# A change to a kernel

A Trainium2 kernel in raw Bass. Each change is traced through the code before it is run; then its result is given, and at the end why.

## The inputs

The reference program's inputs, by name, type and shape:

~~~text
x: float32 [3125, 64]
src: int32 [103125]
dst: int32 [103125]
edge_attr_64: float32 [103125, 64]
edge_attr_9: float32 [103125, 9]
L0_gnn_W_l: float32 [64, 64]
L0_gnn_b_l: float32 [64]
L0_gnn_W_r: float32 [64, 64]
L0_gnn_gamma: float32 [64]
L0_gnn_beta: float32 [64]
L1_gnn_W: float32 [64, 64]
L1_gnn_b: float32 [64]
L2_gnn_Wq: float32 [64, 128]
L2_gnn_Cqk: float32 [64, 9, 128]
L2_gnn_Cv: float32 [64, 9, 128]
L2_gnn_k_w1: float32 [64, 64]
L2_gnn_k_b1: float32 [64]
L2_gnn_k_w2: float32 [64, 128]
L2_gnn_k_b2: float32 [128]
L2_gnn_v_w1: float32 [64, 64]
L2_gnn_v_b1: float32 [64]
L2_gnn_v_w2: float32 [64, 128]
L2_gnn_v_b2: float32 [128]
L2_gnn_W_out: float32 [128, 64]
L2_gnn_W_self: float32 [64, 64]
L2_gnn_gamma: float32 [64]
L2_gnn_beta: float32 [64]
L3_gnn_W_msg: float32 [128, 64]
L3_gnn_b_msg: float32 [64]
L3_gnn_W_upd: float32 [128, 64]
L3_gnn_b_upd: float32 [64]
~~~

## The kernel

This version passes the check below. Parts that the changes do not touch are left out, as marked.

~~~python
from contextlib import ExitStack
import concourse.bass as bass
from concourse import mybir
F32 = mybir.dt.float32
F32R = mybir.dt.float32r
BF16 = mybir.dt.bfloat16
FP16 = mybir.dt.float16
I32 = mybir.dt.int32
ALU = mybir.AluOpType
ACT = mybir.ActivationFunctionType
AX_X = mybir.AxisListType.X
P = 128
D = 64
N = 3125
E = 103125
TG = 4
GE = TG * P
# ... lines 18 to 26 left out
KC = 5
# ... lines 28 to 30 left out
COLG = 32
# ... lines 32 to 57 left out
    def sem(self, name):
        handle = self.nc.alloc_semaphore(f"{self.name}_{name}")
        self.sems.append(handle)
        return handle
    def sb(self, name, shape, dt=F32):
        return self.ctx.enter_context(self.nc.sbuf_tensor(f"{self.name}_{name}", shape, dt))
# ... lines 64 to 73 left out
def split_rows(eng, step, pieces, rows, rest, first, last):
    eng.tensor_copy(pieces[:, :, 0:D], rows).then_inc(step, 1)
    eng.wait_ge(step, first + 1)
    eng.tensor_tensor(rest, rows, pieces[:, :, 0:D], ALU.subtract).then_inc(step, 1)
    eng.wait_ge(step, first + 2)
    eng.tensor_copy(pieces[:, :, D:2 * D], rest).then_inc(step, 1)
    eng.wait_ge(step, first + 3)
    eng.tensor_tensor(pieces[:, :, 3 * D:4 * D], rest, pieces[:, :, D:2 * D], ALU.subtract).then_inc(last, 1)
def setup(nc, dram, sb):
    with ExitStack() as ctx:
        ph = Phase(nc, ctx, "setup")
# ... lines 85 to 109 left out
        paths = {name: ph.sb(name, [P, KC - 1, HD]) for name in ("L2_Cqk", "L2_Cv")}
# ... lines 111 to 154 left out
        for rows in (slice(0, D), slice(D, P)):
# ... lines 156 to 163 left out
        for name, half in (("L2_Cqk", slice(0, D)), ("L2_Cv", slice(D, P))):
            loads.append((paths[name][:], dram[name][0:(KC - 1) * P, :].rearrange("(c p) o -> p c o", p=P)))
            loads.append((sb["L2_C_last"][half, :], dram[name][(KC - 1) * P:, :]))
# ... lines 167 to 182 left out
        def _(act):
# ... lines 184 to 190 left out
            nc.scalar.copy(sb["win_base"][0:1, :], turn_ps[0:1, 0:GK * P]).then_inc(copied, 1)
            act.wait_ge(turned, 2)
            for s in range(SLOTS):
                nc.scalar.copy(sb["lo_tab"][:, s, :], lo_ps[s][:].rearrange("p k g -> p (k g)")).then_inc(copied, 1)
            act.wait_ge(padded, 64)
        @block.gpsimd
        def _(pool):
# ... lines 198 to 209 left out
            pool.memset(sb["ident"][:], 0.0).then_inc(ident_zero, 1)
# ... lines 211 to 216 left out
            pool.affine_select(out=sb["ident"][:], in_=sb["ident"][:], compare_op=ALU.not_equal, fill=1.0,
# ... lines 218 to 227 left out
        def _(pe):
# ... lines 229 to 235 left out
            for k in range(GK):
                mm = nc.tensor.matmul(turn_ps[0:1, k * P:(k + 1) * P], win_base[:, k:k + 1], sb["ident"][:],
# ... lines 238 to 248 left out
            for s in range(SLOTS):
                for k in range(GK):
                    mm = nc.tensor.transpose(lo_ps[s][:, k, :], lo_f[:, k, s, :], sb["ident"][:])
# ... lines 252 to 254 left out
            for s in range(SLOTS):
                for k in range(GK):
                    mm = nc.tensor.transpose(key_ps[s][:, k, :], off[:, k, s, :], sb["ident"][:])
                mm.then_inc(turned, 1)
        @block.vector
        def _(dve):
# ... lines 261 to 328 left out
            dve.tensor_reduce(head[:], sb["ident"][:].rearrange("p (d h) -> p h d", h=H), AX_X, ALU.add).then_inc(headed, 1)
# ... lines 330 to 336 left out
            for k, name in enumerate(("L2_Cqk", "L2_Cv")):
# ... lines 338 to 350 left out
            for k in range(2):
                cols = slice(k * half, (k + 1) * half)
# ... lines 353 to 382 left out
def window_starts(nc, sb, group):
    last = min(group + LOADED, NG)
    return nc.values_load_multi_w_load_instructions(
        sb["win_base"][0:1, group:last], engines=[mybir.EngineType.DVE], min_val=0, max_val=(NWIN - 1) * W,
        skip_runtime_bounds_check_because="each base was clamped to the last window when it was made")[1]
def add_group(nc, dve, sums, group, bases, added, tables):
    i = group % CGR
    turns = len(tables)
    if group >= turns:
        dve.wait_ge(added, group - turns + 1)
    window = tables[group % turns][:, :, bass.ds(bases[group % LOADED], W)]
    return dve.tensor_tensor(window, window, sums[:, :, i * W:(i + 1) * W], ALU.add)
def count_and_sum(nc, dram, sb):
    with ExitStack() as ctx:
        ph = Phase(nc, ctx, "count")
# ... lines 398 to 405 left out
        bank = [ph.ps(f"bank{b}", [P, 512]) for b in range(4)]
# ... lines 407 to 434 left out
        def _(pe):
            def apply(j, hi):
                if hi == 0:
# ... lines 438 to 440 left out
                cols = sb["chunk"][j % KEPT][:, hi, :]
                nc.tensor.matmul(sums[j % 2][:, 0, 0:CCOL], sb["pieces"][:, hi, 0:2 * D], cols, start=(hi == 0),
                                 stop=(hi == HB - 1))
                mm = nc.tensor.matmul(sums[j % 2][:, 1, 0:CCOL], sb["pieces"][:, hi, 2 * D:4 * D], cols,
                                      start=(hi == 0), stop=(hi == HB - 1))
                if hi == HB - 1:
                    mm.then_inc(applied, 1)
            for g in range(NG):
# ... lines 449 to 452 left out
                for s in range(SLOTS):
                    mm = nc.tensor.matmul(bank[g % 4][:, 0:KEYS], lo_hot[g % RING][:, s, :], key_hot[g % RING][:, s, :],
# ... lines 455 to 458 left out
            for hi in range(HB):
                apply(CHUNKS - 1, hi)
        @block.scalar
        def _(act):
            def tally_of(j, hi):
                if hi == 0:
                    act.wait_ge(evacuated, CGR * (j + 1))
                n = HB * j + hi
                if n >= 4:
                    act.wait_ge(tallied, n - 3)
                nc.scalar.activation(junk[:, n % 4, :], sb["chunk"][j % KEPT][:, hi, :], ACT.Copy,
                                     accum_out=tally[:, hi, j:j + 1]).then_inc(tallied, 1)
            for g in range(NG):
# ... lines 472 to 477 left out
                nc.scalar.copy(sb["chunk"][j % KEPT][:, :, i * W:(i + 1) * W],
                               bank[g % 4][:, 0:KEYS].rearrange("p (h w) -> p h w", w=W)).then_inc(evacuated, 1)
                if j >= 1 and i < HB:
                    tally_of(j - 1, i)
            for hi in range(HB):
                tally_of(CHUNKS - 1, hi)
# ... lines 484 to 490 left out
def weighted_sum(nc, dram, sb):
    with ExitStack() as ctx:
        ph = Phase(nc, ctx, "sum1")
# ... lines 494 to 533 left out
        def _(pe):
            pe.wait_ge(pieces_done, 1)
            for j in range(CHUNKS):
# ... lines 537 to 539 left out
                for hi in range(HB):
                    cols = sb["chunk"][j % KEPT][:, hi, :]
                    nc.tensor.matmul(sums[j % 2][:, 0, 0:CCOL], sb["pieces"][:, hi, 0:2 * D], cols, start=(hi == 0),
                                     stop=(hi == HB - 1))
                    mm = nc.tensor.matmul(sums[j % 2][:, 1, 0:CCOL], sb["pieces"][:, hi, 2 * D:4 * D], cols,
                                          start=(hi == 0), stop=(hi == HB - 1))
# ... lines 546 to 561 left out
    mm = nc.tensor.matmul(ps[:, 0:whole * D], ones, t[:, a:a + whole, :].rearrange("p b d -> p (b d)"),
                          start=(k == 0), stop=False)
    if k == len(SPANS) - 1:
        mm = nc.tensor.matmul(ps[:, 0:D], ones[0:LAST, :], t[0:LAST, HB - 1, :], start=False, stop=True)
    return mm
class Norm:
    def __init__(self, nc, ph, sb):
        self.nc, self.sb = nc, sb
# ... lines 570 to 592 left out
    def batch_dve(self, h, sum_ps, sq_ps, gamma):
# ... lines 594 to 596 left out
        dve.tensor_reduce(f[:, 0, :], sum_ps[:, 0:width].rearrange("p (b d) -> p d b", d=D), AX_X, ALU.add
# ... lines 598 to 642 left out
def layer0(nc, sb):
    with ExitStack() as ctx:
        ph = Phase(nc, ctx, "layer0")
# ... lines 646 to 651 left out
        sum_ps, sq_ps = ph.ps("sum_ps", [P, 512]), ph.ps("sq_ps", [P, 512])
# ... lines 653 to 655 left out
        def _(pe):
            for k, (a, b) in enumerate(SPANS):
                for i in range(b - a):
                    cols = slice((a + i) * P, (a + i + 1) * P)
# ... lines 660 to 671 left out
                if k >= 1:
                    norm.batch_sums(h, sum_ps, k - 1)
            norm.batch_sums(h, sum_ps, len(SPANS) - 1)
            norm.batch_square_sums(sq_ps)
        @block.vector
        def _(dve):
# ... lines 678 to 689 left out
            norm.batch_dve(h, sum_ps, sq_ps, sb["L0_gamma"][:])
# ... lines 691 to 704 left out
def turn_and_project(nc, sb, x, ready, weight, turned, evicted, made, x_ps, y_ps, freed):
# ... lines 706 to 714 left out
    for q, (a, b) in enumerate(QUADS):
# ... lines 716 to 719 left out
        for i in range(b - a):
            mm = nc.tensor.transpose(x_ps[q % 2][0:D, i * P:(i + 1) * P], x[:, a + i, :], sb["ident"][:])
# ... lines 722 to 725 left out
def layer1(nc, dram, sb):
    with ExitStack() as ctx:
        ph = Phase(nc, ctx, "layer1")
# ... lines 729 to 739 left out
        def _(pe):
            for k, (a, b) in enumerate(SPANS):
                pe.wait_ge(merged, k + 1)
                for i in range(b - a):
                    cols = slice((a + i) * P, (a + i + 1) * P)
# ... lines 745 to 750 left out
        def _(dve):
            for k, (a, b) in enumerate(SPANS):
                cols = slice(a * P, b * P)
# ... lines 754 to 770 left out
        def _(act):
            norm.layer_act(x)
            for q, (a, b) in enumerate(QUADS):
                act.wait_ge(turned, q + 1)
                nc.scalar.copy(sb["x_t"][:, a * P:b * P], x_ps[q % 2][0:D, 0:(b - a) * P]).then_inc(evicted, 1)
# ... lines 776 to 784 left out
def layer2(nc, dram, sb):
    with ExitStack() as ctx:
        ph = Phase(nc, ctx, "layer2")
# ... lines 788 to 801 left out
        sum_ps = ph.ps("sum_ps", [P, 512])
# ... lines 803 to 807 left out
        def _(pe):
# ... lines 809 to 812 left out
            def turn(q):
# ... lines 814 to 816 left out
                for i in range(b - a):
                    mm = nc.tensor.transpose(row_ps[q % 2][:, i * P:(i + 1) * P], acc[:, (a + i) * P:(a + i + 1) * P],
                                             sb["ident"][:])
                mm.then_inc(acc_turned, 1)
            def back(q):
# ... lines 822 to 825 left out
                for i in range(b - a):
                    mm = nc.tensor.transpose(back_ps[q % 2][:, i * P:(i + 1) * P], weighted[q % 2][:, i, :],
                                             sb["ident"][:])
# ... lines 829 to 842 left out
            for q in range(len(QUADS) + 1):
                if q < len(QUADS):
                    back(q)
# ... lines 846 to 850 left out
            for k in range(len(SPANS)):
                mm = column_sums(nc, sb["ones"][:], h, sum_ps, k)
# ... lines 853 to 856 left out
        def _(dve):
# ... lines 858 to 864 left out
            dve.tensor_scalar(flat, den_ps[:, 0:HB * H], H / COLG, 1e-16, ALU.mult, ALU.add).then_inc(shifted, 1)
# ... lines 866 to 883 left out
            norm.batch_dve(h, sum_ps, den_ps, sb["L2_gamma"][:])
# ... lines 885 to 894 left out
                                  sb["L3_b_msg"][:].unsqueeze(1).to_broadcast([P, b - a, D]), ALU.add).then_inc(y_out, 1)
        @block.scalar
        def _(act):
            for q, (a, b) in enumerate(QUADS):
                act.wait_ge(turned_back, q + 1)
                if q >= 2:
                    act.wait_ge(out_done, q - 1)
                nc.scalar.copy(acc_n[q % 2][:, 0:(b - a) * P], back_ps[q % 2][:, 0:(b - a) * P]).then_inc(acc_out, 1)
            norm.batch_act(h)
            norm.layer_act(x)
            for q, (a, b) in enumerate(QUADS):
                act.wait_ge(turned, q + 1)
                nc.scalar.copy(sb["x_t"][:, a * P:b * P], row_ps[q % 2][0:D, 0:(b - a) * P]).then_inc(evicted, 1)
        @block.sync
        def _(sp):
            sp.dma_start(x[:], dram["x_twice"][0:HB * P, 0:D].rearrange("(b p) f -> p b f", p=P)).then_inc(loaded, 16)
            sp.wait_ge(y_out, len(QUADS))
            for half, name in enumerate(("a_rows", "b_rows")):
                sp.dma_start(dram[name][0:HB * P, :].rearrange("(b p) f -> p b f", p=P),
                             ab[:, :, half * D:(half + 1) * D]).then_inc(stored, 16)
            sp.wait_ge(stored, 32)
def layer3(nc, sb, out):
    with ExitStack() as ctx:
        ph = Phase(nc, ctx, "layer3")
        near_done, far_done, scaled, joined, x_sum, stored = (
            ph.sem(n) for n in ("near_done", "far_done", "scaled", "joined", "x_sum", "stored"))
        norm = Norm(nc, ph, sb)
        h = ph.sb("h", [P, HB, D])
        near = [ph.ps(f"near{k}", [P, 512]) for k in range(4)]
        far = [ph.ps(f"far{k}", [P, 512]) for k in range(4)]
        block = ctx.enter_context(nc.Block())
        x = sb["x_rows"]
        @block.tensor
        def _(pe):
            for k, (a, b) in enumerate(SPANS):
                for i in range(b - a):
                    mm = nc.tensor.matmul(near[k][:, i * D:(i + 1) * D], sb["acc"][0:D, (a + i) * P:(a + i + 1) * P],
                                          sb["L3_W_upd_a"][:], start=True, stop=True)
                mm.then_inc(near_done, 1)
                nc.tensor.matmul(far[k][:, 0:(b - a) * D], sb["ones"][0:1, :], across(sb["L3_b_upd"][:], k)[0:1, :, :],
                                 start=True, stop=False)
                for i in range(b - a):
                    mm = nc.tensor.matmul(far[k][:, i * D:(i + 1) * D], sb["x_t"][:, (a + i) * P:(a + i + 1) * P],
                                          sb["L3_W_upd_x"][:], start=False, stop=(i == b - a - 1))
                mm.then_inc(far_done, 1)
        @block.vector
        def _(dve):
            for k, (a, b) in enumerate(SPANS):
                dve.wait_ge(near_done, k + 1)
                dve.tensor_tensor(h[:, a:b, :], by_block(near[k], k), per_node(sb["rec_rows"], k), ALU.mult
                                  ).then_inc(scaled, 1)
                dve.wait_ge(scaled, k + 1)
                dve.wait_ge(far_done, k + 1)
                dve.tensor_tensor(h[:, a:b, :], h[:, a:b, :], by_block(far[k], k), ALU.add).then_inc(joined, 1)
                dve.wait_ge(joined, k + 1)
                dve.scalar_tensor_tensor(out=x[:, a:b, :], in0=h[:, a:b, :], scalar=0.0, in1=x[:, a:b, :],
                                         op0=ALU.max, op1=ALU.add).then_inc(x_sum, 1)
            norm.layer_dve(x, x_sum, 0)
        @block.scalar
        def _(act):
            norm.layer_act(x)
        @block.sync
        def _(sp):
            for k, (a, b) in enumerate(SPANS):
                sp.wait_ge(norm.x_done, k + 1)
                full = min(b, HB - 1)
                sp.dma_start(out[a * P:full * P, :].rearrange("(b p) f -> p b f", p=P), x[:, a:full, :]).then_inc(stored, 16)
            sp.dma_start(out[(HB - 1) * P:N, :], x[0:LAST, HB - 1, :]).then_inc(stored, 16)
            sp.wait_ge(stored, 16 * (len(SPANS) + 1))
def attention_loop(nc, dram, sb):
    with ExitStack() as ctx:
        ph = Phase(nc, ctx, "attn")
        two = range(2)
        idx_ready = [ph.sem(f"idx_ready{p}") for p in two]
        rows_in = [ph.sem(f"rows_in{p}") for p in two]
        feat_in = [ph.sem(f"feat_in{p}") for p in two]
        sh_in = [ph.sem(f"sh_in{p}") for p in two]
# ... lines 972 to 985 stand in the diff
        COPIES = 1 + TG
        pool_go, pe_go = ph.sem("pool_go"), ph.sem("pe_go")
        idx = [ph.sb(f"idx{p}", [P, TG], I32) for p in two]
        rows = [ph.sb(f"rows{p}", [P, TG, 2 * D]) for p in two]
        feat = [ph.sb(f"feat{p}", [P, GE // 2]) for p in two]
        sh = [ph.sb(f"sh{p}", [P, KC, GE]) for p in two]
        dst = [ph.sb(f"dst{p}", [P, GE]) for p in two]
        qwin = [ph.sb(f"qwin{p}", [P, TG, HD]) for p in two]
        xt = [ph.sb(f"xt{p}", [P, GE]) for p in two]
        z = ph.sb("z", [P, 2, GE])
        z_last = [ph.sb(f"z_last{p}", [P, GE]) for p in two]
        z_hi = [ph.sb(f"z_hi{p}", [P, KC - 1, GE], F32R) for p in two]
        z_lo = [ph.sb(f"z_lo{p}", [P, KC - 1, GE], F32R) for p in two]
        hid = [ph.sb(f"hid{p}", [P, GE]) for p in two]
        wk = ph.sb("wk", [P, GE])
        wv = ph.sb("wv", [P, GE])
        pick = [ph.sb(f"pick{p}", [P, TG, P]) for p in two]
        onehot = [ph.sb(f"onehot{p}", [P, TG, P]) for p in two]
        u = ph.sb("u", [P, GE])
        vw = [ph.sb(f"vw{p}", [P, GE]) for p in two]
        vx = ph.sb("vx", [P, GE])
        mask = [ph.sb(f"mask{p}", [P, GE + 1]) for p in two]
# ... lines 1008 to 1013 stand in the diff
        sums = [ph.sb(f"sums{p}", [P, 2, TG, P]) for p in two]
        b_xt, b_hid_vt, b_q, b_wk_sum, b_wv_den, b_k, b_v, b_attn = (
            ph.ps(n, [P, 512]) for n in ("b_xt", "b_hid_vt", "b_q", "b_wk_sum", "b_wv_den", "b_k", "b_v", "b_attn"))
        block = ctx.enter_context(nc.Block())
        def run_rounds(eng, prepare, body):
            prepare(0, 0, 0)
            body(0, 0, 0, True, True, False)
            body(1, 0, 1, True, True, True)
            body(2, 1, 0, True, True, True)
            body(3, 1, 1, True, True, True)
            with eng.Fori(2, G // 2 - 2) as n:
                for p in two:
                    body(2 * n + p, n, p, True, True, True)
            body(G - 4, G // 2 - 2, 0, True, True, True)
            body(G - 3, G // 2 - 2, 1, True, True, True)
            body(G - 2, G // 2 - 1, 0, True, True, True)
            body(G - 1, G // 2 - 1, 1, False, True, True)
            body(G, G // 2, 0, False, False, True)
        def after(g, n, p):
            return g + 1, n + p, 1 - p
        def is_first(g, k):
            return isinstance(g, int) and g == k
        def in_two(g, n, p):
            return g + 2, n + 1, p
        def has_two(g):
            return not isinstance(g, int) or g + 2 < G
        @block.scalar
        def _(act):
            def stage_idx(g, p):
                nc.scalar.copy(idx[p][:], sb["src_i"][:, bass.ds(TG * g, TG)]).then_inc(idx_ready[p], 1)
            def empty_num(g, p):
                act.wait_ge(sum_ps, g + 1)
                if not (is_first(g, 0) or is_first(g, 1)):
                    act.wait_ge(added, STEPS * (g - 1))
                nc.scalar.copy(sums[p][:, 0], b_wk_sum[:].rearrange("p (t c) -> p t c", t=TG)).then_inc(sum_sb, 1)
            def empty_den(p):
                for t in range(TG):
                    mine = slice(t * COLG, (t + 1) * COLG)
                    nc.scalar.copy(sums[p][mine, 1, t, :], b_wv_den[mine, t * P:(t + 1) * P]).then_inc(sum_sb, 1)
            def take_rows(g, n, p):
                act.wait_ge(xt_ps, g + 1)
                nc.scalar.copy(xt[p][:], b_xt[:]).then_inc(xt_sb, 1)
                stage_idx(g + 2, p)
            def make_onehot(g, p):
                if not (is_first(g, 0) or is_first(g, 1)):
                    act.wait_ge(sum_ps, g - 1)
                for t in range(TG):
                    nc.scalar.activation(onehot[p][:, t, :], sb["iota_row"][:], ACT.Abs, scale=-1.0,
                                         bias=sb["dst_local"][:, bass.ds(TG * g + t, 1)]).then_inc(apart, 1)
                act.wait_ge(apart, TG * (g + 1))
                nc.scalar.activation(onehot[p][:], onehot[p][:], ACT.Relu, scale=-1.0, bias=sb["ones"][:, 0:1]
                                     ).then_inc(onehot_ready, 1)
            def hidden(g, p):
                act.wait_ge(hid_ps, g + 1)
                for half, bank in enumerate((b_hid_vt, b_attn)):
# ... lines 1069 to 1075 stand in the diff
                if next:
                    high(g + 1, q, 0)
                    high(g + 1, q, 1)
                if not (is_first(g, 0) or is_first(g, 1)):
                    empty_den(p)
# ... lines 1081 to 1099 stand in the diff
                    take_rows(*in_two(g, n, p))
                if back:
                    empty_num(g - 1, q)
                if front:
                    act.wait_ge(shifted, 2 * g + 2)
                    nc.scalar.activation(ex[p][:], ex[p][:], ACT.Exp).then_inc(ex_sb, 1)
                if is_first(g, G):
                    empty_den(q)
            def first(g, n, p):
                take_rows(g, n, p)
                for c in range(3):
                    high(g, p, c)
                hidden(g, p)
                high(g, p, 3)
                take_rows(*after(g, n, p))
            stage_idx(0, 0)
            stage_idx(1, 1)
            act.wait_ge(dve_set, 6)
            run_rounds(act, first, body)
        @block.gpsimd
        def _(pool):
            def gather(g, n, p, first):
                pool.wait_ge(idx_ready[p], n + 1)
                if not first:
                    pool.wait_ge(xt_ps, g - 1)
                pool.sem_inc(pool_go, 1)
                for t in range(TG):
                    pool.indirect_dma_start(
                        rows[p][:, t, :], None, dram["x_twice"],
                        bass.IndirectOffsetOnAxis(ap=idx[p][:, t:t + 1], axis=0)).then_inc(rows_in[p], 16)
            def fade(g, p):
                base = nc.values_load_multi_w_load_instructions(
                    sb["dst_i"][0:1, bass.ds(TG * g, 1)], engines=[mybir.EngineType.Pool], min_val=0, max_val=PADN,
                    skip_runtime_bounds_check_because="dst holds node numbers below N, and PADN")[1][0]
                factor = ex[p][:, GE:GE + 1].unsqueeze(1).to_broadcast([P, 2, 1])
                pool.wait_ge(ex_sb, g + 1)
                pool.wait_ge(topped, min(g + 2, G) if isinstance(g, int) else g + 2)
                if not is_first(g, 0):
                    pool.wait_ge(added, STEPS * g)
                pool.sem_inc(pool_go, 1)
                first_col = sb["acc_den"][:, :, bass.ds(base, 1)]
                pool.tensor_tensor(first_col, first_col, factor, ALU.mult).then_inc(added, 1)
            def add(g, p):
                bases = window_bases(nc, mybir.EngineType.Pool, sb, TG * g)
                pool.wait_ge(sum_sb, COPIES * (g + 1))
                pool.wait_ge(low_ready, (KC - 1) * (min(g + 4, G) if isinstance(g, int) else g + 4))
                for t in range(TG):
                    pool.wait_ge(added, STEPS * g + t + 1)
                    pool.sem_inc(pool_go, 1)
                    window = sb["acc_den"][:, :, bass.ds(bases[t], P)]
                    pool.tensor_tensor(window, window, sums[p][:, :, t, :], ALU.add).then_inc(added, 1)
            pool.memset(sb["acc_den"][:], 0.0).then_inc(acc_clear, 1)
            for p in two:
                gather(p, 0, p, True)
            pool.wait_ge(acc_clear, 1)
            gather(2, 1, 0, False)
            gather(3, 1, 1, False)
            gather(4, 2, 0, False)
            fade(0, 0)
            gather(5, 2, 1, False)
            add(0, 0)
            fade(1, 1)
            gather(6, 3, 0, False)
            with pool.Fori(0, G // 2 - 4) as n:
                add(2 * n + 1, 1)
                fade(2 * n + 2, 0)
                gather(2 * n + 7, n + 3, 1, False)
                add(2 * n + 2, 0)
                fade(2 * n + 3, 1)
                gather(2 * n + 8, n + 4, 0, False)
            add(G - 7, 1)
            fade(G - 6, 0)
            gather(G - 1, G // 2 - 1, 1, False)
            for g in range(G - 6, G - 1):
                add(g, g % 2)
                fade(g + 1, (g + 1) % 2)
            add(G - 1, 1)
        @block.sync
        def _(sp):
            def load(g, n, p, first):
                edges = bass.ds(g * GE, GE)
                if not first:
                    sp.wait_ge(pick_ready, g - 1)
                sp.dma_start(dst[p][:], dram["dst_near"][bass.ds(g * GE, GE)].partition_broadcast(P)
                             ).then_inc(dst_in[p], 16)
                if not first:
                    sp.wait_ge(hid_ps, g - 1)
                for half in two:
                    sp.dma_start(feat[p][half * D:(half + 1) * D, :],
                                 dram["edge_feat"][:, bass.ds(g * GE + half * (GE // 2), GE // 2)]).then_inc(feat_in[p], 16)
                bases = window_bases(nc, mybir.EngineType.SP, sb, TG * g)
                if not first:
                    sp.wait_ge(z_ready, KC * (g - 1))
                for k in two:
                    sp.dma_start(sh[p][k * D:(k + 1) * D, :, :], dram["edge_sh"][k::2, edges].partition_broadcast(D)
                                 ).then_inc(sh_in[p], 16)
                if not first:
                    sp.wait_ge(q_ps, g - 1)
                for t in range(TG):
                    sp.dma_start(qwin[p][:, t, :], dram["q_rows"][bass.ds(bases[t], P), :]).then_inc(qwin_in[p], 16)
                if not first:
                    sp.wait_ge(topped, g - 1)
                sp.dma_start(mask[p][:, 0:GE], dram["dst_step"][bass.ds(g * GE, GE)].partition_broadcast(P)
                             ).then_inc(mask_in[p], 16)
            for p in two:
                load(p, 0, p, True)
            with sp.Fori(1, G // 2) as n:
                for p in two:
                    load(2 * n + p, n, p, False)
        @block.tensor
        def _(pe):
            def prepare(g, n, p):
                pe.wait_ge(rows_in[p], 64 * (n + 1))
                if not is_first(g, 0):
                    pe.wait_ge(xt_sb, g)
                for t in range(TG):
                    mm = nc.tensor.transpose(b_xt[:, t * P:(t + 1) * P], rows[p][:, t, :], sb["ident"][:])
                mm.then_inc(xt_ps, 1)
            def hidden(g, n, p):
                pe.wait_ge(feat_in[p], 32 * (n + 1))
                if not is_first(g, 0):
                    pe.wait_ge(hid_sb, 2 * g)
                if not (is_first(g, 0) or is_first(g, 1)):
                    pe.wait_ge(shifted, 2 * (g - 1))
                nc.tensor.matmul(b_hid_vt[:, 0:GE // 2], sb["L2_w1"][0:D, :], feat[p][0:D, :], start=True, stop=True)
                nc.tensor.matmul(b_attn[:, 0:GE // 2], sb["L2_w1"][D:P, :], feat[p][D:P, :], start=True,
                                 stop=True).then_inc(hid_ps, 1)
            def pick_q(g, n, p):
                pe.wait_ge(qwin_in[p], 64 * (n + 1))
                pe.wait_ge(pick_ready, g + 1)
                for t in range(TG):
                    mm = nc.tensor.matmul(b_q[:, t * P:(t + 1) * P], qwin[p][:, t, :], pick[p][:, t, :],
# ... lines 1232 to 1256 stand in the diff
                    pe.wait_ge(hid_sb, 2 * (g + 1))
                    if is_first(g, 1):
                        pe.wait_ge(w_sb, 2)
                    elif back:
                        pe.wait_ge(sum_sb, COPIES * (g - 1))
                        pe.sem_inc(pe_go, 1)
# ... lines 1263 to 1298 stand in the diff
                    mm.then_inc(sum_ps, 1)
            def first(g, n, p):
                prepare(g, n, p)
                hidden(g, n, p)
                pick_q(g, n, p)
                prepare(*after(g, n, p))
            run_rounds(pe, first, body)
        @block.vector
        def _(dve):
            dve.memset(run[1][:], LOWEST).then_inc(dve_set, 1)
            dve.memset(mask[0][:, GE:GE + 1], 0.0).then_inc(dve_set, 1)
            dve.memset(mask[1][:, GE:GE + 1], 0.0).then_inc(dve_set, 1)
            dve.memset(zero[:], 0.0).then_inc(dve_set, 1)
            for p in two:
                dve.memset(sums[p][:, 1], 0.0).then_inc(dve_set, 1)
            def backward(t, n):
                a = t[:]
                return bass.AP(a.tensor, a.offset + n - 1, [list(a.ap[0]), [-1, GE]])
            def make_pick(g, n, p):
                dve.wait_ge(dst_in[p], 16 * (n + 1))
                if not (is_first(g, 0) or is_first(g, 1)):
                    dve.wait_ge(q_ps, g - 1)
# ... lines 1321 to 1332 stand in the diff
                    dve.wait_ge(low_ready, (KC - 1) * g)
                dve.tensor_tensor(z[:, c % 2, :], xt[p][:], sh[p][:, c, :], ALU.mult).then_inc(z_ready, 1)
            def low(g, n, p, c):
                dve.wait_ge(high_sb, (KC - 1) * g + c + 1)
# ... lines 1337 to 1343 stand in the diff
                for c in range(KC - 3):
# ... lines 1345 to 1350 stand in the diff
                if not is_first(g, 0):
                    dve.wait_ge(vt_ps, g)
                dve.tensor_tensor(vx[:], ex[p][:, 0:GE], vw[p][:], ALU.mult).then_inc(vx_ready, 1)
            def maxima(g, n, p):
                q = 1 - p
                dve.wait_ge(attn_ps, g + 1)
                dve.wait_ge(mask_in[p], 16 * (n + 1))
                dve.tensor_tensor_scan(run[p][:], mask[p][:, 0:GE], b_attn[:], run[q][:, GE - 1:GE],
                                       ALU.add, ALU.max).then_inc(ran, 1)
                dve.wait_ge(ran, g + 1)
                dve.tensor_tensor_scan(backward(top, GE), backward(mask[p], GE + 1), backward(run[p], GE), LOWEST,
                                       ALU.add, ALU.max).then_inc(topped, 1)
                dve.wait_ge(topped, g + 1)
                if not (is_first(g, 0) or is_first(g, 1)):
                    dve.wait_ge(added, STEPS * (g - 2) + 1)
                dve.tensor_tensor(ex[p][:, 0:GE], b_attn[:], top[:], ALU.subtract).then_inc(shifted, 1)
                dve.scalar_tensor_tensor(out=ex[p][:, GE:GE + 1], in0=run[q][:, GE - 1:GE], scalar=top[:, 0:1],
                                         in1=zero[:], op0=ALU.subtract, op1=ALU.min).then_inc(shifted, 1)
            def body(g, n, p, next, front, back):
                if next:
                    split_begin(*after(g, n, p))
                if back:
# ... lines 1373 to 1382 stand in the diff
                    dve.tensor_tensor(u[:], b_k[:], wk[:], ALU.mult).then_inc(kw_ready, 1)
                    dve.wait_ge(q_ps, g + 1)
                    dve.wait_ge(kw_ready, g + 1)
                    dve.tensor_tensor(u[:], b_q[:], u[:], ALU.mult).then_inc(u_ready, 1)
# ... lines 1387 to 1399 stand in the diff
def message_loop(nc, dram, sb):
    with ExitStack() as ctx:
        ph = Phase(nc, ctx, "msg")
        two = range(2)
        idx_ready = [ph.sem(f"idx_ready{p}") for p in two]
        rows_in = [ph.sem(f"rows_in{p}") for p in two]
        dst_in = [ph.sem(f"dst_in{p}") for p in two]
        bwin_in = [ph.sem(f"bwin_in{p}") for p in two]
        pick_ready, onehot_ready, picked, pre_ready, msg_ready, sums_ready, added, pool_go, acc_clear = (
            ph.sem(n) for n in ("pick_ready", "onehot_ready", "picked", "pre_ready", "msg_ready", "sums_ready", "added",
                                "pool_go", "acc_clear"))
        idx = [ph.sb(f"idx{p}", [P, TG], I32) for p in two]
        rows = [ph.sb(f"rows{p}", [P, TG, D]) for p in two]
        dst = [ph.sb(f"dst{p}", [P, TG, P]) for p in two]
        bwin = [ph.sb(f"bwin{p}", [P, TG, D]) for p in two]
        pick = [ph.sb(f"pick{p}", [P, TG, P]) for p in two]
        onehot = [ph.sb(f"onehot{p}", [P, TG, P]) for p in two]
        pre = [ph.sb(f"pre{p}", [P, TG, D]) for p in two]
        msg = [ph.sb(f"msg{p}", [P, TG, D]) for p in two]
        at_dst = [ph.ps(f"at_dst{p}", [P, 512]) for p in two]
        sums = [ph.ps(f"sums{p}", [P, TG, P]) for p in two]
        block = ctx.enter_context(nc.Block())
        def is_first(g, k):
            return isinstance(g, int) and g == k
        def run_steps(eng, step):
            for g in range(4):
                step(g, g // 2, g % 2)
            with eng.Fori(2, G // 2 - 1) as n:
                for p in two:
                    step(2 * n + p, n, p)
            step(G - 2, G // 2 - 1, 0)
            step(G - 1, G // 2 - 1, 1, last=True)
        @block.scalar
        def _(act):
            def stage(g, p):
                nc.scalar.copy(idx[p][:], sb["src_i"][:, bass.ds(TG * g, TG)]).then_inc(idx_ready[p], 1)
            def relu(g, p, first):
                act.wait_ge(pre_ready, g + 1)
                if not first:
                    act.wait_ge(sums_ready, g - 1)
                nc.scalar.activation(msg[p][:], pre[p][:], ACT.Relu).then_inc(msg_ready, 1)
            for p in two:
                stage(p, p)
            for p in two:
                relu(p, p, True)
                stage(p + 2, p)
            with act.Fori(1, G // 2 - 1) as n:
                for p in two:
                    relu(2 * n + p, p, False)
                    stage(2 * n + p + 2, p)
            for p in two:
                relu(G - 2 + p, p, False)
        @block.gpsimd
        def _(pool):
            def gather(g, n, p, first):
                pool.wait_ge(idx_ready[p], n + 1)
                if not first:
                    pool.wait_ge(pre_ready, g - 1)
                pool.sem_inc(pool_go, 1)
                for t in range(TG):
                    pool.indirect_dma_start(
                        rows[p][:, t, :], None, dram["a_rows"],
                        bass.IndirectOffsetOnAxis(ap=idx[p][:, t:t + 1], axis=0)).then_inc(rows_in[p], 16)
            for p in two:
                gather(p, 0, p, True)
            with pool.Fori(1, G // 2) as n:
                for p in two:
                    gather(2 * n + p, n, p, False)
        @block.sync
        def _(sp):
            def load(g, p, first):
                if not first:
                    sp.wait_ge(pick_ready, g - 1)
                sp.dma_start(dst[p][:].rearrange("p t e -> p (t e)"),
                             dram["dst_near"][bass.ds(g * GE, GE)].partition_broadcast(P)).then_inc(dst_in[p], 16)
                if not first:
                    sp.wait_ge(picked, g - 1)
# ... lines 1477 to 1510 left out
        def _(dve):
            def make_pick(g, n, p):
                dve.wait_ge(dst_in[p], 16 * (n + 1))
                dve.tensor_scalar(pick[p][:].rearrange("p t e -> p (t e)"), dst[p][:].rearrange("p t e -> p (t e)"),
                                  sb["iota_col"][:, 0:1], None, ALU.is_equal).then_inc(pick_ready, 1)
# ... lines 1516 to 1537 left out
            def step(g, n, p, last=False):
                join(g, n, p)
                if not last:
                    make_pick(g + 1, n + p, 1 - p)
# ... lines 1542 to 1547 left out
            make_pick(0, 0, 0)
# ... lines 1549 to 1551 left out
def program(nc, dram, out):
    Phase.sems.clear()
    with ExitStack() as ctx:
        sb = {}
# ... lines 1556 to 1562 left out
        table("ident", [P, P])
# ... lines 1564 to 1583 left out
        for name in ("L2_Cqk_hi", "L2_Cqk_lo", "L2_Cv_hi", "L2_Cv_lo"):
            table(name, [P, KC - 1, HD], F32R)
        table("L2_C_last", [P, HD])
# ... lines 1587 to 1632 left out
def kernel(**inputs):
# ... lines 1634 to 1641 left out
    arrays = {
# ... lines 1643 to 1653 left out
        "L2_Cqk": a["L2_gnn_Cqk"].transpose(1, 0, 2).reshape(S_SH * D, HD),
# ... lines 1655 to 1660 left out
    for name in ("L2_Cqk", "L2_Cv", "L2_k_w2", "L2_v_w2", "L2_k_b2", "L2_v_b2", "L2_Wq"):
# ... lines 1662 to 1671 left out
~~~

## The check

Each version is built for the chip and then run in the instruction-level simulator with its race detector on. The run must end, and the outputs must be finite and agree with the reference within bounds. A version can fail by a data race, a semaphore race, a deadlock, NaN or inf, wrong values, a read of memory that it has not written, or a refusal by the build. The simulator fills memory that was never written with NaN and refuses most reads of bytes that still belong to an earlier tile.

## Change 1, to the kernel above

~~~diff
--- before.py
+++ after.py
@@ -972,14 +972,14 @@
         dst_in = [ph.sem(f"dst_in{p}") for p in two]
         mask_in = [ph.sem(f"mask_in{p}") for p in two]
         qwin_in = [ph.sem(f"qwin_in{p}") for p in two]
-        xt_ps, hid_ps, q_ps, w_ps, k_ps, v_ps, vt_ps, attn_ps, sum_ps = (
-            ph.sem(n) for n in ("xt_ps", "hid_ps", "q_ps", "w_ps", "k_ps", "v_ps", "vt_ps", "attn_ps", "sum_ps"))
+        xt_ps, hid_ps, q_ps, w_ps, k_ps, v_ps, vt_ps, et_ps, attn_ps, sum_ps = (
+            ph.sem(n) for n in ("xt_ps", "hid_ps", "q_ps", "w_ps", "k_ps", "v_ps", "vt_ps", "et_ps", "attn_ps", "sum_ps"))
         (pick_ready, z_ready, low_ready, ran, topped, shifted, onehot_ready, kw_ready, u_ready, vw_ready,
          dve_set) = (
             ph.sem(n) for n in ("pick_ready", "z_ready", "low_ready", "ran", "topped", "shifted", "onehot_ready",
                                 "kw_ready", "u_ready", "vw_ready", "dve_set"))
-        xt_sb, hid_sb, w_sb, ex_sb, vt_sb, sum_sb, high_sb, apart = (
-            ph.sem(n) for n in ("xt_sb", "hid_sb", "w_sb", "ex_sb", "vt_sb", "sum_sb", "high_sb", "apart"))
+        xt_sb, hid_sb, w_sb, ex_sb, vt_sb, et_sb, packed, sum_sb, high_sb, apart = (
+            ph.sem(n) for n in ("xt_sb", "hid_sb", "w_sb", "ex_sb", "vt_sb", "et_sb", "packed", "sum_sb", "high_sb", "apart"))
         vx_ready = ph.sem("vx_ready")
         added, acc_clear = ph.sem("added"), ph.sem("acc_clear")
         STEPS = 1 + TG
@@ -1008,6 +1008,7 @@
         run = [ph.sb(f"run{p}", [P, GE]) for p in two]
         top = ph.sb("top", [P, GE])
         ex = [ph.sb(f"ex{p}", [P, GE + 1]) for p in two]
+        ex_packed = ph.sb("ex_packed", [P, P])
         zero = ph.sb("zero", [P, 1])
         vt = ph.sb("vt", [P, TG, HD])
         et = ph.sb("et", [P, TG, COLG])
@@ -1069,7 +1070,7 @@
                     nc.scalar.activation(hid[p][:, half * (GE // 2):(half + 1) * (GE // 2)], bank[:, 0:GE // 2], ACT.Relu,
                                          bias=sb["L2_b1"][:, 0:1]).then_inc(hid_sb, 1)
             def high(g, p, c):
-                act.wait_ge(z_ready, KC * g + c + 2)
+                act.wait_ge(z_ready, KC * g + c + 1)
                 nc.scalar.copy(z_hi[p][:, c, :], z[:, c % 2, :]).then_inc(high_sb, 1)
             def body(g, n, p, next, front, back):
                 q = 1 - p
@@ -1081,19 +1082,23 @@
                 if next:
                     high(g + 1, q, 2)
                     hidden(g + 1, q)
+                    high(g + 1, q, 3)
                 if front:
                     act.wait_ge(w_ps, g + 1)
                     if not is_first(g, 0):
                         act.wait_ge(vw_ready, g)
                     nc.scalar.activation(wk[:], b_wk_sum[:], ACT.Identity, bias=sb["L2_k_b2"][:, 0:1]).then_inc(w_sb, 1)
-                if next:
-                    high(g + 1, q, 3)
                 if front:
                     nc.scalar.activation(wv[:], b_wv_den[:], ACT.Identity, bias=sb["L2_v_b2"][:, 0:1]).then_inc(w_sb, 1)
                 if back:
+                    act.wait_ge(ex_sb, g)
+                    for t in range(TG):
+                        mine = slice(t * COLG, (t + 1) * COLG)
+                        nc.scalar.copy(ex_packed[mine, :], ex[q][mine, t * P:(t + 1) * P]).then_inc(packed, 1)
                     act.wait_ge(vt_ps, g)
                     nc.scalar.copy(vt[:], b_hid_vt[:].rearrange("p (t c) -> p t c", t=TG)).then_inc(vt_sb, 1)
-                    nc.scalar.copy(et[:], b_wv_den[:].rearrange("p (t c) -> p t c", t=TG)[:, :, 0:COLG]).then_inc(vt_sb, 1)
+                    act.wait_ge(et_ps, g)
+                    nc.scalar.copy(et[:], b_wv_den[:, 0:TG * COLG].rearrange("p (t c) -> p t c", t=TG)).then_inc(et_sb, 1)
                 if front:
                     make_onehot(g, p)
                 if has_two(g):
@@ -1232,25 +1237,25 @@
                                           start=True, stop=True)
                 mm.then_inc(q_ps, 1)
             def last_part(g, p):
-                pe.wait_ge(z_ready, KC * g + 1)
+                pe.wait_ge(z_ready, KC * (g + 1))
                 if not is_first(g, 0):
                     pe.wait_ge(vw_ready, g)
-                nc.tensor.matmul(b_k[:], sb["L2_C_last"][0:D, :], z_last[p][0:D, :], start=True, stop=False)
-                nc.tensor.matmul(b_v[:], sb["L2_C_last"][D:P, :], z_last[p][D:P, :], start=True, stop=False)
-            def split_product(bank, name, g, p, waits):
+                nc.tensor.matmul(b_k[:], sb["L2_C_last"][0:D, :], z_last[p][0:D, :], start=False, stop=True)
+                return nc.tensor.matmul(b_v[:], sb["L2_C_last"][D:P, :], z_last[p][D:P, :], start=True, stop=False)
+            def split_product(bank, name, g, p, first):
                 hi, lo = sb[name + "_hi"], sb[name + "_lo"]
                 for c in range(KC - 1):
-                    if waits:
+                    if first:
                         pe.wait_ge(low_ready, (KC - 1) * g + c + 1)
-                    nc.tensor.matmul(bank[:], hi[:, c, :], z_hi[p][:, c, :], start=False, stop=False)
+                    nc.tensor.matmul(bank[:], hi[:, c, :], z_hi[p][:, c, :], start=(first and c == 0), stop=False)
                     nc.tensor.matmul(bank[:], lo[:, c, :], z_hi[p][:, c, :], start=False, stop=False)
-                    mm = nc.tensor.matmul(bank[:], hi[:, c, :], z_lo[p][:, c, :], start=False, stop=(c == KC - 2))
+                    mm = nc.tensor.matmul(bank[:], hi[:, c, :], z_lo[p][:, c, :], start=False,
+                                          stop=(not first and c == KC - 2))
                 return mm
             def body(g, n, p, next, front, back):
                 q = 1 - p
                 if front:
-                    last_part(g, p)
-                    split_product(b_k, "L2_Cqk", g, p, True).then_inc(k_ps, 1)
+                    split_product(b_k, "L2_Cqk", g, p, True)
                 if next:
                     hidden(*after(g, n, p))
                 if front:
@@ -1263,36 +1268,38 @@
                     nc.tensor.matmul(b_wk_sum[:], sb["L2_w2"][0:D, :], hid[p][0:D, :], start=True, stop=True)
                     nc.tensor.matmul(b_wv_den[:], sb["L2_w2"][D:P, :], hid[p][D:P, :], start=True,
                                      stop=True).then_inc(w_ps, 1)
+                    last_part(g, p).then_inc(k_ps, 1)
                     split_product(b_v, "L2_Cv", g, p, False).then_inc(v_ps, 1)
                 if back:
                     pe.wait_ge(vx_ready, g)
-                    if front:
-                        pe.wait_ge(w_sb, 2 * (g + 1))
-                    else:
-                        pe.wait_ge(sum_sb, COPIES * (g - 1))
                     if next:
                         pe.wait_ge(hid_sb, 2 * (g + 2) - 1)
                     for t in range(TG):
-                        nc.tensor.transpose(b_hid_vt[:, t * P:(t + 1) * P], vx[:, t * P:(t + 1) * P], sb["ident"][:])
-                    for t in range(TG):
-                        mm = nc.tensor.transpose(b_wv_den[:, t * P:(t + 1) * P], ex[q][:, t * P:(t + 1) * P],
-                                                 sb["ident"][:])
+                        mm = nc.tensor.transpose(b_hid_vt[:, t * P:(t + 1) * P], vx[:, t * P:(t + 1) * P], sb["ident"][:])
                     mm.then_inc(vt_ps, 1)
                 if front:
                     pe.wait_ge(u_ready, g + 1)
                     if next:
                         pe.wait_ge(hid_sb, 2 * (g + 2))
                     nc.tensor.matmul(b_attn[:], sb["head_sum"][:], u[:], start=True, stop=True).then_inc(attn_ps, 1)
+                if back:
+                    if front:
+                        pe.wait_ge(w_sb, 2 * (g + 1))
+                    else:
+                        pe.wait_ge(sum_sb, COPIES * (g - 1))
+                    pe.wait_ge(packed, TG * g)
+                    nc.tensor.transpose(b_wv_den[:, 0:P], ex_packed[:], sb["ident"][:]).then_inc(et_ps, 1)
                 if next:
                     pick_q(*after(g, n, p))
                 if has_two(g):
                     prepare(*in_two(g, n, p))
                 if back:
-                    pe.wait_ge(vt_sb, 2 * g)
+                    pe.wait_ge(vt_sb, g)
                     pe.wait_ge(onehot_ready, g)
                     for t in range(TG):
                         nc.tensor.matmul(b_wk_sum[:, t * P:(t + 1) * P], vt[:, t, :], onehot[q][:, t, :],
                                          start=True, stop=True)
+                    pe.wait_ge(et_sb, g)
                     for t in range(TG):
                         mm = nc.tensor.matmul(b_wv_den[t * COLG:(t + 1) * COLG, t * P:(t + 1) * P], et[:, t, :],
                                               onehot[q][:, t, :], start=True, stop=True)
@@ -1321,12 +1328,13 @@
                 dve.tensor_scalar(pick[p][:].rearrange("p t e -> p (t e)"), dst[p][:], sb["iota_col"][:, 0:1], None,
                                   ALU.is_equal).then_inc(pick_ready, 1)
             def make_last(g, n, p):
-                dve.wait_ge(sh_in[p], 32 * (n + 1))
-                dve.wait_ge(xt_sb, g + 1)
                 if not (is_first(g, 0) or is_first(g, 1)):
                     dve.wait_ge(k_ps, g - 1)
                 dve.tensor_tensor(z_last[p][:], xt[p][:], sh[p][:, KC - 1, :], ALU.mult).then_inc(z_ready, 1)
             def make(g, n, p, c):
+                if c == 0:
+                    dve.wait_ge(sh_in[p], 32 * (n + 1))
+                    dve.wait_ge(xt_sb, g + 1)
                 if c >= 2:
                     dve.wait_ge(low_ready, (KC - 1) * g + c - 1)
                 elif not is_first(g, 0):
@@ -1337,7 +1345,6 @@
                 dve.tensor_tensor(z_lo[p][:, c, :], z[:, c % 2, :], z_hi[p][:, c, :].bitcast(F32),
                                   ALU.subtract).then_inc(low_ready, 1)
             def split_begin(*group):
-                make_last(*group)
                 make(*group, 0)
                 make(*group, 1)
             def split_end(*group):
@@ -1345,6 +1352,8 @@
                     low(*group, c)
                     make(*group, c + 2)
                 low(*group, KC - 3)
+                make_last(*group)
+                low(*group, KC - 2)
             def weigh(g, p):
                 dve.wait_ge(ex_sb, g + 1)
                 dve.wait_ge(vw_ready, g + 1)
@@ -1373,10 +1382,6 @@
                     weigh(g - 1, 1 - p)
                 if next:
                     split_end(*after(g, n, p))
-                if has_two(g):
-                    make_pick(*in_two(g, n, p))
-                if next:
-                    low(*after(g, n, p), KC - 2)
                 if front:
                     dve.wait_ge(k_ps, g + 1)
                     dve.wait_ge(w_sb, 2 * g + 1)
@@ -1387,13 +1392,14 @@
                     dve.wait_ge(v_ps, g + 1)
                     dve.wait_ge(w_sb, 2 * g + 2)
                     dve.tensor_tensor(vw[p][:], b_v[:], wv[:], ALU.mult).then_inc(vw_ready, 1)
+                if has_two(g):
+                    make_pick(*in_two(g, n, p))
                 if front:
                     maxima(g, n, p)
             def first(g, n, p):
                 make_pick(g, n, p)
                 split_begin(g, n, p)
                 split_end(g, n, p)
-                low(g, n, p, KC - 2)
                 make_pick(*after(g, n, p))
             dve.wait_ge(dve_set, 6)
             run_rounds(dve, first, body)
~~~

### Trace

1. The diff, hunk by hunk.
 - Semaphores `et_ps`, `et_sb` and `packed` are new.
 - SBUF `ex_packed` [128,128] fp32 is new, 512 bytes per partition.
 - `high` waits for `KC*g+c+1` instead of `+2`.
 - ACT `body`: `high(3)` comes before the `w_ps` wait. Four 32-partition copies fill `ex_packed`, and `et` is copied from `b_wv_den[:, 0:128]` behind `et_ps`. `vt_sb` rises once per group.
 - PE: the `b_k` group opens in `split_product` and closes in `last_part`, which now stands after the w2 matmuls and carries `k_ps`. `b_v` opens in `last_part`.
 - PE: one transpose of `ex_packed` after the `b_attn` matmul replaces four transposes of `ex`. The `w_sb`/`sum_sb` waits move with it, and `et_sb` is awaited before the denominator matmuls.
 - DVE: `make_last` moves to the end of `split_end`, before `low(3)`. The `sh_in`/`xt_sb` waits move into `make(0)`, and `make_pick(g+2)` moves after `vw`.

2. `z_ready` numbering. For g=0, `make(0..3)` give 1..4 and `make_last` gives 5. `high(0,·,c)` waits for c+1, so 1..4. For g=7 the values are 36..39, then 40. `last_part` waits for `KC*(g+1)` = 40, exactly `make_last`. SP's reload of `sh` waits for `KC*(g-1)`, the end of group g-2, `make_last` included. The counts agree.

3. The `z` slots. `make(2)` waits for `low_ready` 4g+1 and `make(3)` for 4g+2. Each `low(c)` waited for `high_sb` 4g+c+1, so both readers of the slot are done. `make(0)` and `make(1)` of a later group wait for `low_ready` 4g, the whole previous group. Closed by those waits.

4. Can `take_rows(g+2)` overwrite `xt[p]` before `make_last(g)` has read it? `high(g,3)` now needs only 5g+4, which does not cover `make_last(g)` at 5g+5. But ACT body g runs `high(g+1,q,0)` before `take_rows(g+2)`, and that waits for 5(g+1)+1. For g=0 this is 6, above `make_last(0)`'s 5. `has_two` implies `next`, so this wait is always present. Closed.

5. `z_last[p]` and `z_hi[p]` reuse. `make_last(g+1)` waits for `k_ps` g. That increment sits on the `b_v` matmul of `last_part(g-1)`, the later reader of `z_last`. The Trainium skill's TensorE page says matmuls start and end in program order, so the `b_k` matmul is done too. For `z_hi`/`z_lo`, DVE passed `v_ps` g in body g-1 before `make(g+1,0)`, and ACT's `high(g+1,0)` waits for that make. Closed.

6. `b_k` opens without the old `vw_ready` wait. Can `start=True` hit group g-1 while DVE reads `b_k`? PE body g-1 executed `pe.wait_ge(u_ready, g)` before its `b_attn` matmul. `u_ready` g follows DVE's `kw_ready` g wait, hence the read of `b_k`. Body g comes later in PE order. For g=0 there is no earlier reader. Closed by `u_ready`. `b_v` keeps the `vw_ready` g wait.

7. Accumulation flags. `b_k`: the first `hi` matmul has start True, eleven have start False, `last_part` has start False and stop True. Nothing else writes that bank between them. `b_v`: `last_part` has start True and stop False, then twelve have start False and the last has stop True. Each bank has one open group. The 64-row matmuls of `last_part` go to two different banks; the next write into `b_v` uses all 128 rows and so shares row groups with its predecessor. DVE reads `b_k` only after `k_ps`. No fault.

8. `ex_packed` contents. For t=0..3, partitions 32t..32t+31 take `ex[q][mine, 128t:128t+128]`, so all 128 partitions are written. Source and destination start at the same partition (0, 32, 64, 96), both in SBUF: legal on ACT. The transpose gives column 32t+c of row e = `ex[32t+c, 128t+e]`; before, `et[e,t,c]` was `ex[c, 128t+e]`. Is that the same value? `ident` rearranged as `"p (d h) -> p h d"` assigns channel p to head p mod H, and `H / COLG` averages COLG/H copies within each 32-row group. With H dividing 32, row 32t+c has the head of row c, and the result lands on partition 32t+c, where `fade` applies that same row's factor. The construction of `head_sum` itself is left out; the printed lines show equal heads.

9. Ordering around `ex_packed`. ACT waits for `ex_sb` g before reading `ex[q]`, and the Exp of g-1 made that count. PE waits for `packed` 4g: 4 in body 1, 4G in body G. ACT's overwrite in body g+1 follows its own `et_ps` g wait. `ex[p]` is rewritten by `maxima(g)`, behind `attn_ps` g+1; PE issued that matmul in body g after passing `packed` 4(g-1) in body g-1, which covers the copies of group g-2. Pool's reader is covered by the `added` wait. Closed.

10. Bank `b_wv_den`. The transpose follows `w_sb` 2(g+1), so `wv` has been read. In body G it follows `sum_sb` 5(G-1): groups up to G-2 have five copies each, the last four from `empty_den(p)` at the start of ACT body G. The denominator matmuls follow `et_sb` g. `b_wk_sum` is overwritten after the same `w_sb`/`sum_sb` wait. `et` and `vt` are rewritten only after `sum_ps` g-1, which `empty_num` awaited. Every region that `empty_den` reads is written. Closed.

11. Bank `b_hid_vt`. PE's vx transposes follow `hid_sb` 2(g+2)-1. The next `hidden` follows PE's own `vt_sb` g wait, and one increment per group makes g the full count. Closed.

12. Deadlock in a middle body g. ACT reaches `high(g+1,3)` needing `make(3)`; DVE needs `high_sb` for 0 and 1, already issued, plus `weigh(g-1)`, whose `ex_sb` g, `vw_ready` g and `vt_ps` g-1 belong to body g-1. ACT `hidden(g+1)` needs `hid_ps`; PE needs `low_ready` 4g+4 and `shifted` 2g, both from body g-1. ACT then does wk, wv and `packed`. PE does w, k, v, the vx transposes, and waits for `u_ready` g+1. DVE finishes `split_end` (`make_last` needs only `k_ps` g), then kw and u. PE issues attention and, with `packed` present, the `et` transpose. ACT resumes at `et_ps`, then `vt_sb`/`et_sb` let the sums run. No cycle.

13. `make_pick(g+2)` moved. PE body g calls `pick_q(g+1)` and needs `pick_ready` g+2, made in DVE body g-1. Its own `q_ps` g+1 wait was already passed for u. SP `load(g+2)` may stand at `topped` g+1, from `maxima(g)`, but it issued dst for g+2 before that. Its waits on `hid_ps`, `z_ready` and `q_ps` come after dst as well. `load(g+1)`'s mask wait is `topped` g, from body g-1. No cycle.

14. The ends. Prologue: ACT `high(0,3)` follows `hidden(0)`, which depends on PE and feat only; DVE then finishes `split_end` and makes pick 1. PE's `prepare(1)` lets ACT take rows 1. Body G: `ex_sb` G, `vx_ready` G, `sum_sb` 5(G-1), `packed` 4G and `et_ps` G are all reachable. Pool's `low_ready` for g+4 groups is met by DVE body g+2, earlier than its consumers require.

15. Semaphore races. `packed`, `et_sb` and `vt_sb` are raised by ACT alone, `et_ps` by PE alone, `z_ready` by DVE alone. The largest new count is 4G. The space and semaphore totals cannot be formed from the printed lines; growth is 512 bytes and three semaphores.

16. Weighing. No fault was found. The riskiest new access is the start of `b_k` without `vw_ready`, closed by `pe.wait_ge(u_ready, g + 1)` of the previous body; next is the overwrite of `xt`, closed by `high(g+1,q,0)`. The residue is the unseen `head_sum` layout and the totals. The forecast is a pass.

Verdict before the run: it passes the check (chance of passing: 88 in 100).

### Result

The version passed the check.

## Why change 1 passed

A near version failed with a data race:

~~~text
RaceCondition: Single-core race (core 0)
READ(attn_ex1) without proper synchronization with prior op WRITE(attn_ex1) which is Activation instruction #6334, but this READ is only synchronized with Activation instructions through #6331.
Prior Instruction I-17949 : ACT Activation wait:S[attn_shifted]>=404 out=[dt.float32@attn_ex1_set:[[513, 128], [1, 513]]] in=[dt.float32@attn_ex1_set:[[513, 128], [1, 513]], 0, 1, 0] func=ActivationFunctionType.Exp  update:S[attn_ex_sb]++1
Current Instruction I-17954 : ACT TensorCopy out=[dt.float32@attn_ex_packed_set:[[128, 32], [1, 128]]] in=[dt.float32@attn_ex1_set:[[513, 32], [1, 128]]]  update:S[attn_packed]++1
~~~

From that version to this one:

~~~diff
--- before.py
+++ after.py
@@ -1092,4 +1092,5 @@
                     nc.scalar.activation(wv[:], b_wv_den[:], ACT.Identity, bias=sb["L2_v_b2"][:, 0:1]).then_inc(w_sb, 1)
                 if back:
+                    act.wait_ge(ex_sb, g)
                     for t in range(TG):
                         mine = slice(t * COLG, (t + 1) * COLG)
~~~

The easiest place to break is the new direct read of `ex[q]` by the Activation engine, right after its own in-place Exp. The line that keeps it right is `act.wait_ge(ex_sb, g)`. The rule comes from the message: an engine's read needs synchronization with its own earlier write, and issue order is not accepted as that.

The near version differs only by lacking that line. Its message pairs the Exp on `attn_ex1` (I-17949, waiting for `attn_shifted` >= 404) with the copy into `attn_ex_packed` (I-17954). Since `2 * g + 2` is 404 at g = 201, this is the Exp of group 201. E and GE give G = 202, so the copy belongs to the closing body G. There `next` and `front` are false, and only the four copies of `empty_den(p)` lie between, which matches the four ids between the two.

In a middle body, `high(g + 1, q, 2)` likely covered the read. It waits for a `z_ready` that DVE raises after `weigh`, and `weigh` itself waits for `ex_sb`. Body G has no such detour, so the explicit wait is needed there. With it, the count 202 is reached only when the last Exp has completed.

On a chip. No chip run of this version is shown, and a pass in the simulator leaves that open.

The trace in hindsight. The forecast was right. Step 9 decided it: it names the `ex_sb` g wait before the read of `ex[q]` and the Exp that supplies the count. It does not say that the closing body is where nothing else orders the pair, and step 16 ranks the `b_k` start as riskier; the near run exposes the `ex` read instead. Step 8 rested on the left-out construction of `head_sum`, and step 15 left the space and semaphore totals open; the pass settles both for the build and the simulator. The trace named no fault that would need a second check.

To carry over. When a change makes an engine read directly what the same engine wrote a few instructions earlier, look for a wait on that write's own semaphore. Test the closing round separately, because the waits that cover the pair in middle rounds may be absent there.
